# A change to a kernel

A Trainium2 kernel in Tile. Each change is traced through the code before it is run; then its result is given, and at the end why.

## The inputs

From the reference program:

~~~python
kernel_name = 'mk_cond_seq_d1_seqx_r2_4bd396'
~~~

The reference program's inputs, by name, type and shape:

~~~text
x: float32 [8, 1024, 512]
cond_1024: float32 [8, 512]
L0_cond_Wqkv: float32 [512, 1536]
L0_cond_Wproj: float32 [512, 512]
L0_cond_bproj: float32 [512]
L0_cond_W1: float32 [512, 2048]
L0_cond_b1: float32 [2048]
L0_cond_W2: float32 [2048, 512]
L0_cond_b2: float32 [512]
L0_cond_g1: float32 [512]
L0_cond_be1: float32 [512]
L0_cond_g2: float32 [512]
L0_cond_be2: float32 [512]
L0_cond_Wada: float32 [512, 3072]
L0_cond_bada: float32 [3072]
~~~

## The kernel

This version passes the check below.

~~~python
from contextlib import ExitStack
import concourse.bass as bass
import concourse.tile as tile
from concourse import mybir
from concourse.bass import ts
from concourse.masks import make_causal_mask, make_identity
from concourse._compat import with_exitstack
F32 = mybir.dt.float32
F32R = mybir.dt.float32r
AF = mybir.ActivationFunctionType
ALU = mybir.AluOpType
AX = mybir.AxisListType
PSUM = bass.MemoryType.PSUM
H = 16
EPS = 1e-5
MASKED = -1e30
@with_exitstack
def kernel_body(
    ctx: ExitStack,
    tc: tile.TileContext,
    x: bass.AP,
    cond: bass.AP,
    Wqkv: bass.AP,
    Wproj: bass.AP,
    bproj: bass.AP,
    W1: bass.AP,
    b1: bass.AP,
    W2: bass.AP,
    b2: bass.AP,
    g1: bass.AP,
    be1: bass.AP,
    g2: bass.AP,
    be2: bass.AP,
    Wada: bass.AP,
    bada: bass.AP,
    out: bass.AP,
):
    nc = tc.nc
    B, T, D = x.shape
    HD = W1.shape[1]
    P = 128
    hd = D // H
    scale = float(hd) ** -0.5
    TB = 512
    NTT = TB // P
    NHALF = T // TB
    NC = D // P
    NF = HD // P
    HPG = P // hd
    NMOD = 6 * NC
    NQ = HD // D
    const = ctx.enter_context(tc.tile_pool(name="const", bufs=1))
    wp = ctx.enter_context(tc.tile_pool(name="wp", bufs=4))
    kvp = ctx.enter_context(tc.tile_pool(name="kvp", bufs=3))
    act = ctx.enter_context(tc.tile_pool(name="act", bufs=2))
    xap = ctx.enter_context(tc.tile_pool(name="xap", bufs=NTT))
    xrp = ctx.enter_context(tc.tile_pool(name="xrp", bufs=NTT + 1))
    pp = ctx.enter_context(tc.tile_pool(name="pp", bufs=1))
    rowp = ctx.enter_context(tc.tile_pool(name="rowp", bufs=1))
    tmp = ctx.enter_context(tc.tile_pool(name="tmp", bufs=2))
    small = ctx.enter_context(tc.tile_pool(name="small", bufs=2))
    ps_st = ctx.enter_context(tc.tile_pool(name="ps_st", bufs=1, space=PSUM))
    ps_po = ctx.enter_context(tc.tile_pool(name="ps_po", bufs=1, space=PSUM))
    ps_l = ctx.enter_context(tc.tile_pool(name="ps_l", bufs=3, space=PSUM))
    ctx.enter_context(tc.manual_schedule())
    blocks = [(b, h) for b in range(B) for h in range(NHALF)]
    NB = len(blocks)
    MM = 853
    TR = 108
    def lin_bank(name):
        return ps_l.tile([P, TB], F32, tag="l", name=name)
    def copy(engine, dst, src):
        if engine is nc.scalar:
            nc.scalar.copy(dst, src)
        else:
            engine.tensor_copy(dst, src)
    def columns(w, i):
        return w[:, ts(i, D)].rearrange("(k p) n -> p k n", p=P)
    def rows_of(w, i):
        return w[ts(i, D), :].rearrange("(k p) n -> p k n", p=P)
    def mlp_steps(n):
        return [(kind, n, i) for kind, i in
                (("u", 0), ("u", 1), ("d", 0), ("u", 2), ("d", 1), ("u", 3), ("d", 2), ("d", 3))]
    def pre_steps(n):
        return [("at", n), ("k", n)], [("q", n), ("v", n)]
    plan = {-1: [("mod", 0), ("mod", 1), ("norm_columns_a",), ("load_xa", 1)]}
    plan[-1] += pre_steps(0)[0] + [("q", 0), ("norm_a", 1), ("v", 0)]
    for w in range(NB):
        steps = [("load_xa", w + 2)] if w + 2 < NB else []
        lead, rest = pre_steps(w + 1) if w + 1 < NB else ([], [])
        steps += lead
        if w == 0:
            steps += [("mod", i) for i in range(2, 6)] + [("other_columns",)]
        if w > 0:
            n = w - 1
            m = mlp_steps(n)
            steps.append(("load_xr", n))
            if blocks[n][1] == 0:
                steps.append(("rows", blocks[n][0], "a"))
            if w == NB - 1:
                steps += late[:3] + [("proj", n), late[3]]
            else:
                steps.append(("proj", n))
            steps += rest
            if blocks[n][1] == 0:
                steps.append(("rows", blocks[n][0], "m"))
            steps.append(("mt", n))
            if w < NB - 2:
                steps += m[:5] + ([("norm_a", w + 2)] if w + 2 < NB else []) + m[5:]
            elif w == NB - 2:
                steps += m[:4]
                late = m[4:]
            else:
                steps += m[:5]
                late = m[5:]
        else:
            steps += rest + [("norm_a", w + 2)]
        plan[w] = steps
    n = NB - 1
    plan[NB] = [("load_xr", n), late[0], ("proj", n)] + late[1:] + [("mt", n)] + mlp_steps(n)
    pieces = {
        "mod": lambda i: columns(Wada, i),
        "k": lambda n: columns(Wqkv, 1),
        "q": lambda n: columns(Wqkv, 0),
        "v": lambda n: columns(Wqkv, 2),
        "proj": lambda n: columns(Wproj, 0),
        "u": lambda n, i: columns(W1, i),
        "d": lambda n, i: rows_of(W2, i),
    }
    order = [
        pieces[step[0]](*step[1:])
        for w in range(-1, NB + 1)
        for step in plan[w]
        if step[0] in pieces
    ]
    costs = {"at": 16 * TR, "mt": 16 * TR, "rows": 16 * TR, "mod": 32 * TR}
    costs.update({kind: 16 * MM for kind in ("k", "q", "v", "proj", "u", "d")})
    def planned_time(w):
        return sum(costs.get(step[0], 0) for step in plan[w])
    ring = []
    taken = [0]
    def fetch(upto):
        while len(ring) < min(upto, len(order)):
            i = len(ring)
            piece = wp.tile([P, NC, D], F32, tag="w", name=f"w_{i}")
            nc.sync.dma_start(piece, order[i])
            ring.append(piece)
    def next_weight():
        i = taken[0]
        taken[0] += 1
        fetch(i + 4 if i == 0 else i + 3)
        return ring[i]
    cond_sb = tmp.tile([P, TB], F32, tag="y", name="cond_sb")[:B, :]
    nc.sync.dma_start(cond_sb, cond)
    vecs = [(g1, NC), (be1, NC), (g2, NC), (be2, NC), (bproj, NC), (b2, NC), (b1, NF), (bada, NMOD)]
    n_rows = sum(n for _, n in vecs)
    rows = tmp.tile([P, TB], F32, tag="y", name="rows")[:n_rows, :P]
    at, r0 = [], 0
    for v, n in vecs:
        nc.scalar.dma_start(rows[r0 : r0 + n, :], v.rearrange("(c p) -> c p", p=P))
        at.append(r0)
        r0 += n
    O_G1, O_BE1, O_G2, O_BE2, O_BPROJ, O_B2, O_B1, O_BADA = at
    def load_x(n, pool, tag):
        b, h = blocks[n]
        tiles = []
        for t in range(NTT):
            xt = pool.tile([P, D], F32, tag=tag, name=f"{tag}_{n}_{t}")
            nc.sync.dma_start(xt, x[b, h * TB + t * P : h * TB + (t + 1) * P, :])
            tiles.append(xt)
        return tiles
    x_pre = {0: load_x(0, xap, "xa")}
    fetch(4)
    ident = const.tile([P, P], F32, tag="ident", name="ident")
    make_identity(nc, ident)
    mask = const.tile([P, P], F32, tag="mask", name="mask")
    make_causal_mask(nc, mask, MASKED)
    eps = const.tile([P, 1], F32, tag="eps", name="eps")
    nc.gpsimd.memset(eps, EPS)
    ones = const.tile([P, P], F32, tag="ones", name="ones")
    nc.gpsimd.memset(ones, 1.0)
    ones_r = const.tile([P, P], F32R, tag="ones_r", name="ones_r")
    nc.vector.tensor_copy(ones_r, ones)
    mcols = []
    for i in range(2):
        mc = const.tile([P, NTT, P], F32, tag=f"mcols{i}", name=f"mcols{i}")
        nc.gpsimd.memset(mc, 0.0)
        mcols.append(mc)
    cond_act = tmp.tile([P, TB], F32, tag="top", name="cond_act", bufs=1)[:B, :]
    nc.scalar.activation(cond_act, cond_sb, AF.Silu)
    pc = lin_bank("pc")[:, : NC * B].rearrange("p (c b) -> p c b", b=B)
    for c in range(NC):
        nc.tensor.transpose(pc[:, c, :], cond_act[:, ts(c, P)], ident[:B, :B])
    condT = const.tile([P, NC, B], F32, tag="condT", name="condT")
    nc.vector.tensor_copy(condT, pc)
    pcols = lin_bank("pcols")[:, :n_rows]
    nc.tensor.transpose(pcols, rows, ident[:n_rows, :n_rows])
    cols = const.tile([P, n_rows], F32, tag="cols", name="cols")
    nc.vector.tensor_copy(cols, pcols)
    modT = const.tile([P, NMOD, B], F32, tag="modT", name="modT")
    def modulation(i):
        piece = next_weight()
        pm = lin_bank(f"pm_{i}")[:, : NC * B].rearrange("p (c b) -> p c b", b=B)
        for c in range(NC):
            for k in range(NC):
                nc.tensor.matmul(
                    pm[:, c, :],
                    piece[:, k, ts(c, P)],
                    condT[:, k, :],
                    start=(k == 0),
                    stop=(k == NC - 1),
                )
            yield 8 * TR
        nc.vector.tensor_tensor(
            modT[:, ts(i, NC), :],
            pm,
            cols[:, O_BADA + i * NC : O_BADA + (i + 1) * NC].unsqueeze(2).to_broadcast([P, NC, B]),
            ALU.add,
        )
    def spread(o):
        return cols[:, o : o + NC].unsqueeze(2).to_broadcast([P, NC, B])
    def norm_columns(name, shift_at, gain_at, o_g, o_b):
        gain = const.tile([P, NC, B], F32, tag=f"gain{name}", name=f"gain{name}")
        shift = const.tile([P, NC, B], F32, tag=f"shift{name}", name=f"shift{name}")
        one_plus = small.tile([P, NC, B], F32, tag="onep", name=f"onep{name}")
        nc.vector.tensor_scalar(one_plus, modT[:, ts(gain_at, NC), :], 1.0, None, ALU.add)
        nc.vector.tensor_tensor(gain, one_plus, spread(o_g), ALU.mult)
        nc.vector.tensor_tensor(shift, one_plus, spread(o_b), ALU.mult)
        nc.vector.tensor_tensor(shift, shift, modT[:, ts(shift_at, NC), :], ALU.add)
        return gain, shift
    def gate_columns(name, gate_at, o_b):
        gate = modT[:, ts(gate_at, NC), :]
        gated_bias = const.tile([P, NC, B], F32, tag=f"gb{name}", name=f"gb{name}")
        nc.vector.tensor_tensor(gated_bias, gate, spread(o_b), ALU.mult)
        return gate, gated_bias
    columns_of = {}
    gate_rows = {}
    def broadcast_row(col, b, name):
        pb = lin_bank(f"pb_{name}_{b}")
        for c in range(NC):
            nc.tensor.matmul(
                pb[:, ts(c, P)],
                col[:, c, b : b + 1].to_broadcast([P, P]),
                ident,
                start=True,
                stop=True,
            )
        row = rowp.tile([P, D], F32, tag=f"row{name}", name=f"row_{name}_{b}")
        nc.scalar.copy(row, pb)
        gate_rows[name] = row
    def gate_broadcasts(b, kind):
        for name in (f"g{kind}", f"gb{kind}"):
            broadcast_row(columns_of[name], b, name)
            yield 8 * TR
    excursions = []
    def excursion(job):
        excursions.append(job)
    def run_excursions(limit=None):
        n = len(excursions) if limit is None else min(limit, len(excursions))
        for _ in range(n):
            excursions.pop(0)()
    hats = {}
    def normalize(tiles, key):
        mv = small.tile([P, NTT, 2], F32, tag="mv", name=f"mv_{key}")
        for t, xt in enumerate(tiles):
            st = small.tile([P, nc.vector.BN_STATS_DIM], F32, tag="st", name=f"st_{key}_{t}")
            nc.vector.bn_stats(st, xt)
            nc.vector.bn_aggr(mv[:, t, :], st)
        def finish():
            rstd = small.tile([P, NTT], F32, tag="rstd", name=f"rstd_{key}")
            nc.scalar.activation(rstd, mv[:, :, 1], AF.Sqrt, bias=eps)
            nc.vector.reciprocal(rstd, rstd)
            got = []
            for t, xt in enumerate(tiles):
                xh = tmp.tile([P, D], F32, tag="hat", name=f"xh_{key}_{t}", bufs=NTT)
                nc.vector.tensor_scalar(
                    xh, xt, mv[:, t, 0:1], rstd[:, t : t + 1], ALU.subtract, ALU.mult
                )
                got.append(xh)
            hats[key] = got
        excursion(finish)
    def modulated(key, gain, shift, b):
        if key not in hats:
            run_excursions()
        got = hats.pop(key)
        xm = act.tile([P, NC, TB], F32, tag="xm", name=f"xm_{key}")
        xm_of[key] = xm
        for c in range(NC):
            pt = lin_bank(f"pt_{key}_{c}")
            for t in range(NTT):
                nc.tensor.transpose(pt[:, ts(t, P)], got[t][:, ts(c, P)], ident)
            yield NTT * TR
            if c % 2:
                nc.vector.tensor_scalar(
                    xm[:, c, :], pt, gain[:, c, b : b + 1], shift[:, c, b : b + 1], ALU.mult, ALU.add
                )
            else:
                nc.scalar.activation(
                    xm[:, c, :], pt, AF.Identity, bias=shift[:, c, b : b + 1], scale=gain[:, c, b : b + 1]
                )
    def accumulate(ps, pairs):
        for i, (lhsT, rhs) in enumerate(pairs):
            nc.tensor.matmul(ps, lhsT, rhs, start=(i == 0), stop=(i == len(pairs) - 1))
            yield MM
    qTs, kTs, vs = {}, {}, {}
    def project_T(xm, n, store, pool, tag):
        piece = next_weight()
        dst = pool.tile([P, NC, TB], F32, tag=tag, name=f"{tag}_{n}")
        store[n] = dst
        for c in range(NC):
            ps = lin_bank(f"p{tag}_{n}_{c}")
            yield from accumulate(ps, [(piece[:, k, ts(c, P)], xm[:, k, :]) for k in range(NC)])
            copy(nc.scalar if c % 2 else nc.vector, dst[:, c, :], ps)
    def project_v(xm, n):
        piece = next_weight()
        v = kvp.tile([P, NTT, D], F32, tag="v", name=f"v_{n}")
        vs[n] = v
        for t in range(NTT):
            ps = lin_bank(f"pv_{n}_{t}")
            yield from accumulate(ps, [(xm[:, k, ts(t, P)], piece[:, k, :]) for k in range(NC)])
            copy(nc.scalar if t % 2 else nc.vector, v[:, t, :], ps)
    residual = {}
    def project_out(n):
        piece = next_weight()
        attT = qTs.pop(n)
        tiles = residual[n]
        for xt in tiles:
            nc.gpsimd.tensor_tensor(xt, xt, gate_rows["gba"], ALU.add)
        for t, xt in enumerate(tiles):
            ps = lin_bank(f"pj_{n}_{t}")
            yield from accumulate(ps, [(attT[:, c, ts(t, P)], piece[:, c, :]) for c in range(NC)])
            y = tmp.tile([P, D], F32, tag="y", name=f"y_{n}_{t}")
            nc.vector.tensor_tensor(y, ps, gate_rows["ga"], ALU.mult)
            nc.vector.tensor_tensor(xt, xt, y, ALU.add)
        normalize(tiles, f"m{n}")
    xm_of, hTs, hidden = {}, {}, set()
    def up(n, q):
        piece = next_weight()
        xm = xm_of[f"m{n}"]
        hT = act.tile([P, NC, TB], F32, tag="hT", name=f"hT_{n}_{q}")
        hTs[n, q] = hT
        for i in range(NC):
            ps = lin_bank(f"ph_{n}_{q}_{i}")
            yield from accumulate(ps, [(piece[:, k, ts(i, P)], xm[:, k, :]) for k in range(NC)])
            f = q * NC + i
            nc.vector.tensor_scalar(hT[:, i, :], ps, cols[:, O_B1 + f : O_B1 + f + 1], None, ALU.add)
        def gelu():
            nc.scalar.activation(hT, hT, AF.Gelu)
            hidden.add((n, q))
        excursion(gelu)
    def down(n, q):
        if (n, q) not in hidden:
            run_excursions()
        b, h = blocks[n]
        piece = next_weight()
        hT = hTs.pop((n, q))
        for t, xt in enumerate(residual[n]):
            ps = lin_bank(f"pd_{n}_{q}_{t}")
            yield from accumulate(ps, [(hT[:, i, ts(t, P)], piece[:, i, :]) for i in range(NC)])
            y = tmp.tile([P, D], F32, tag="y", name=f"z_{n}_{q}_{t}")
            nc.vector.tensor_tensor(y, ps, gate_rows["gm"], ALU.mult)
            if q == 0:
                nc.gpsimd.tensor_tensor(xt, xt, gate_rows["gbm"], ALU.add)
            nc.gpsimd.tensor_tensor(xt, xt, y, ALU.add)
            if q == NQ - 1:
                nc.sync.dma_start(out[b, h * TB + t * P : h * TB + (t + 1) * P, :], xt)
    def perform(step):
        kind = step[0]
        if kind == "mod":
            yield from modulation(step[1])
        elif kind == "norm_columns_a":
            columns_of["a"] = norm_columns("a", 0, 1, O_G1, O_BE1)
        elif kind == "other_columns":
            columns_of["ga"], columns_of["gba"] = gate_columns("a", 2, O_BPROJ)
            columns_of["m"] = norm_columns("m", 3, 4, O_G2, O_BE2)
            columns_of["gm"], columns_of["gbm"] = gate_columns("m", 5, O_B2)
        elif kind == "load_xa":
            x_pre[step[1]] = load_x(step[1], xap, "xa")
        elif kind == "load_xr":
            n = step[1]
            residual[n] = load_x(n, xap, "xa") if n == NB - 2 else load_x(n, xrp, "xr")
        elif kind == "norm_a":
            normalize(x_pre.pop(step[1]), f"a{step[1]}")
        elif kind in ("at", "mt"):
            n = step[1]
            yield from modulated(f"{kind[0]}{n}", *columns_of[kind[0]], blocks[n][0])
        elif kind == "k":
            yield from project_T(xm_of[f"a{step[1]}"], step[1], kTs, kvp, "kT")
        elif kind == "q":
            yield from project_T(xm_of[f"a{step[1]}"], step[1], qTs, act, "qT")
        elif kind == "v":
            yield from project_v(xm_of[f"a{step[1]}"], step[1])
        elif kind == "rows":
            yield from gate_broadcasts(*step[1:])
        elif kind == "proj":
            yield from project_out(step[1])
        elif kind == "u":
            yield from up(*step[1:])
        elif kind == "d":
            yield from down(*step[1:])
    def linear(w):
        for step in plan[w]:
            yield from perform(step)
    stream = {"it": None, "spent": 0, "due": 0.0}
    def pull(until):
        while stream["it"] is not None and stream["spent"] < until:
            ns = next(stream["it"], None)
            if ns is None:
                stream["it"] = None
            else:
                stream["spent"] += ns
    def drain():
        pull(float("inf"))
    def width(k, h):
        i = k - h * NTT
        return TB - max(i, 0) * P
    groups = [(n, g) for n in range(NB) for g in range(NC)]
    def score_units(n, g):
        h = blocks[n][1]
        return [(n, g, qt, kh) for kh in range(h + 1) for qt in range(NTT)]
    units = [u for ng in groups for u in score_units(*ng)]
    first_unit, at_unit = {}, 0
    for ng in groups:
        first_unit[ng] = at_unit
        at_unit += len(score_units(*ng))
    unit_at = [0]
    maxima = {}
    rows_due = []
    m_rows = {}
    def keys_of(n, kh):
        return kTs[n - blocks[n][1] + kh]
    def scores(n, g, qt, kh):
        h = blocks[n][1]
        w = (qt + 1) * P if kh == h else TB
        if (n, g) not in maxima:
            maxima[n, g] = small.tile([P, 2, NTT, HPG], F32, tag="mx", name=f"mx_{n}_{g}")
        mx = maxima[n, g]
        sc = ps_st.tile([P, HPG, TB], F32, tag="st", name=f"sc_{n}_{g}_{qt}_{kh}")
        for j in range(HPG):
            r = slice(j * hd, (j + 1) * hd)
            nc.tensor.matmul(
                sc[:, j, :w],
                qTs[n][r, g, ts(qt, P)],
                keys_of(n, kh)[r, g, :w],
                start=True,
                stop=True,
            )
        if kh == h:
            nc.vector.tensor_tensor(
                sc[:, :, w - P : w],
                sc[:, :, w - P : w],
                mask.unsqueeze(1).to_broadcast([P, HPG, P]),
                ALU.add,
            )
        nc.vector.tensor_reduce(mx[:, kh, qt, :], sc[:, :, :w], axis=AX.X, op=ALU.max)
        if (kh, qt) == (h, NTT - 1):
            negate_maxima(n, g, h)
        return 400 + 2.1 * HPG * w / 4 + (700 if kh == h else 0)
    def negate_maxima(n, g, h):
        mx = maxima.pop((n, g))
        m = mx[:, 0, :, :]
        if h:
            nc.vector.tensor_tensor(m, m, mx[:, 1, :, :], ALU.max)
        mc = mcols[(n * NC + g) % 2]
        split = mc.rearrange("p t (j c) -> p t j c", c=hd)
        high, low = split[:, :, :, 0], split[:, :, :, 1]
        nc.vector.tensor_scalar(high.bitcast(F32R), m, -1.0, None, ALU.mult)
        nc.vector.scalar_tensor_tensor(low, m, -1.0, high, ALU.mult, ALU.subtract)
        rows_due.append((n, g, mc))
    def maxima_rows():
        while rows_due:
            n, g, mc = rows_due.pop(0)
            pm = lin_bank(f"pmx_{n}_{g}")
            for qt in range(NTT):
                nc.tensor.transpose(pm[:, ts(qt, P)], mc[:, qt, :], ident)
            row = tmp.tile([P, TB], F32R, tag="mrow", name=f"mrow_{n}_{g}")
            nc.scalar.copy(row, pm)
            m_rows[n, g] = row
    free_p = list(range(3))
    outs, totals = {}, {}
    def weights_T(n, g, k):
        h = blocks[n][1]
        w = width(k, h)
        q0 = TB - w
        kT = keys_of(n, k // NTT)
        qT = qTs[n]
        st = ps_st.tile([P, HPG, TB], F32, tag="st", name=f"st_{n}_{g}_{k}")
        for j in range(HPG):
            r = slice(j * hd, (j + 1) * hd)
            nc.tensor.matmul(
                st[:, j, :w], kT[r, g, ts(k % NTT, P)], qT[r, g, q0:], start=True, stop=False
            )
        row = m_rows[n, g]
        for j in range(HPG):
            r = slice(j * hd, (j + 1) * hd)
            nc.tensor.matmul(st[:, j, :w], ones_r[r, :], row[r, q0:], start=False, stop=True)
        slot = free_p.pop(0)
        pT = pp.tile([P, HPG, TB], F32, tag=f"p{slot}", name=f"pT_{n}_{g}_{k}")
        nc.scalar.activation(pT[:, :, :w], st[:, :, :w], AF.Exp, scale=scale)
        if k >= h * NTT:
            nc.gpsimd.affine_select(
                pT[:, :, :P],
                pT[:, :, :P],
                pattern=[[0, HPG], [1, P]],
                compare_op=ALU.is_ge,
                fill=0.0,
                base=0,
                channel_multiplier=-1,
            )
        return pT, slot
    def weigh(n, g, k, pT):
        h = blocks[n][1]
        last = (h + 1) * NTT - 1
        w = width(k, h)
        if k == 0:
            outs[n, g] = ps_po.tile([P, TB], F32, tag="o", name=f"po_{n}_{g}")
        po = outs[n, g]
        v = vs[n - h + k // NTT]
        for j in range(HPG):
            r = slice(j * hd, (j + 1) * hd)
            nc.tensor.matmul(
                po[r, TB - w :],
                v[:, k % NTT, g * P + j * hd : g * P + (j + 1) * hd],
                pT[:, j, :w],
                start=(k == 0),
                stop=(k == last),
                skip_group_check=True,
            )
    deferred = []
    def run_deferred(limit=None):
        for _ in range(len(deferred) if limit is None else min(limit, len(deferred))):
            deferred.pop(0)()
    def finish(n, g):
        acc, slot = totals.pop((n, g))
        ps = lin_bank(f"sums_{n}_{g}")
        for j in range(HPG):
            r = slice(j * hd, (j + 1) * hd)
            nc.tensor.matmul(ps[r, :], ones[:, :hd], acc[:, j, :], start=True, stop=True)
        free_p.append(slot)
        top = tmp.tile([P, TB], F32, tag="top", name=f"top_{n}_{g}", bufs=1)
        rec = tmp.tile([P, TB], F32, tag="rec", name=f"rec_{n}_{g}", bufs=1)
        nc.scalar.copy(rec, ps)
        nc.scalar.copy(top, outs.pop((n, g)))
        half = TB // 2
        def invert(i):
            part = rec[:, i * half : (i + 1) * half]
            nc.vector.reciprocal(part, part)
        def quotient():
            invert(1)
            nc.gpsimd.tensor_tensor(qTs[n][:, g, :], top, rec, ALU.mult)
        deferred.append(lambda: invert(0))
        deferred.append(quotient)
    def attend():
        previous = None
        for n in range(NB):
            h = blocks[n][1]
            n_slots = (h + 1) * NTT
            slots = []
            for g in range(NC):
                nxt = groups.index((n, g)) + 1
                for k in range(n_slots):
                    upto = len(units)
                    if nxt < len(groups):
                        lo, m = first_unit[groups[nxt]], len(score_units(*groups[nxt]))
                        upto = lo + min(m, -(-(k + 2) * m // n_slots))
                        if k == n_slots - 1 and nxt + 1 < len(groups):
                            upto += max(1, len(score_units(*groups[nxt + 1])) // n_slots)
                    slots.append((g, k, upto))
            at, needs = unit_at[0], 0.0
            for g, k, upto in slots:
                needs += exp_need(n, k)
                while at < upto:
                    needs += score_need(*units[at])
                    at += 1
            begin(n, planned_time(n) / needs)
            for g, k, upto in slots:
                pT, slot = weights_T(n, g, k)
                run_excursions(1)
                maxima_rows()
                gap(exp_need(n, k))
                if previous is not None:
                    close(*previous)
                if k > 0:
                    w = width(k, h)
                    acc = totals[n, g][0]
                    nc.gpsimd.tensor_tensor(
                        acc[:, :, TB - w :], acc[:, :, TB - w :], pT[:, :, :w], ALU.add
                    )
                previous = (n, g, k, pT, slot)
                while unit_at[0] < upto:
                    ns = score_need(*units[unit_at[0]])
                    next_scores()
                    run_deferred(1)
                    gap(ns / 2)
                    run_deferred(1)
                    gap(ns / 2)
            drain()
            run_deferred()
        close(*previous)
        run_deferred()
    def close(n, g, k, pT, slot):
        weigh(n, g, k, pT)
        if k == 0:
            totals[n, g] = (pT, slot)
        else:
            free_p.append(slot)
        if k == (blocks[n][1] + 1) * NTT - 1:
            finish(n, g)
    def next_scores():
        scores(*units[unit_at[0]])
        unit_at[0] += 1
    def begin(w, rate):
        stream["it"] = linear(w)
        stream["spent"] = 0
        stream["due"] = 0.0
        stream["rate"] = rate
    def gap(ns):
        stream["due"] += ns * stream["rate"]
        pull(stream["due"])
    def exp_need(n, k):
        return 450 + 1700 * width(k, blocks[n][1]) / TB - 850 * width(k, blocks[n][1]) / TB
    def score_need(n, g, qt, kh):
        h = blocks[n][1]
        w = (qt + 1) * P if kh == h else TB
        return 400 + 2100 * w / TB + (700 if kh == h else 0)
    normalize(x_pre.pop(0), "a0")
    run_excursions()
    begin(-1, 1.0)
    pull(planned_time(-1) - 16 * MM)
    run_excursions()
    for _ in range(NTT):
        ns = score_need(*units[unit_at[0]])
        next_scores()
        gap(0)
        pull(stream["spent"] + ns)
    maxima_rows()
    next_scores()
    drain()
    attend()
    begin(NB, 1.0)
    drain()
    run_excursions()
_INS = [
    "x",
    "cond_1024",
    "L0_cond_Wqkv",
    "L0_cond_Wproj",
    "L0_cond_bproj",
    "L0_cond_W1",
    "L0_cond_b1",
    "L0_cond_W2",
    "L0_cond_b2",
    "L0_cond_g1",
    "L0_cond_be1",
    "L0_cond_g2",
    "L0_cond_be2",
    "L0_cond_Wada",
    "L0_cond_bada",
]
_OUTS = [((8, 1024, 512), "float32")]
def kernel(**inputs):
    import numpy as _np
    import concourse.bacc as _bacc
    import concourse.tile as _tile
    from concourse import mybir as _mybir
    from concourse.bass_utils import run_bass_kernel_spmd as _run
    nc = _bacc.Bacc("TRN2", target_bir_lowering=False, num_devices=1)
    arrays, args = {}, []
    for name in _INS:
        a = _np.ascontiguousarray(inputs[name])
        arrays[f"in_{name}_dram"] = a
        args.append(
            nc.dram_tensor(
                f"in_{name}_dram", a.shape, _mybir.dt.from_np(a.dtype), kind="ExternalInput"
            ).ap()
        )
    for i, (shape, dtype) in enumerate(_OUTS):
        dt = _mybir.dt.from_np(_np.dtype(dtype))
        args.append(nc.dram_tensor(f"out_{i}_dram", shape, dt, kind="ExternalOutput").ap())
    with _tile.TileContext(nc) as tc:
        kernel_body(tc, *args)
    r = _run(nc, [arrays], core_ids=[0])
    got = tuple(r.results[0][f"out_{i}_dram"] for i in range(len(_OUTS)))
    return got[0]
~~~

## The check

Each version is built for the chip and then run in the instruction-level simulator with its race detector on. The run must end, and the outputs must be finite and agree with the reference within bounds. A version can fail by a data race, a semaphore race, a deadlock, NaN or inf, wrong values, a read of memory that it has not written, or a refusal by the build. The simulator fills memory that was never written with NaN and refuses most reads of bytes that still belong to an earlier tile. Tile gives a tile its slot at its first write; tiles of one tag take their slots in the order in which the code first writes them, while other ready work may be reordered; a deadlock over slots is found when the kernel is built.

## Change 1, to the kernel above

~~~diff
--- before.py
+++ after.py
@@ -74,6 +74,10 @@
             nc.scalar.copy(dst, src)
         else:
             engine.tensor_copy(dst, src)
+    def matmul(ps, lhsT, rhs, start, stop):
+        for j in range(HPG):
+            r = slice(j * hd, (j + 1) * hd)
+            nc.tensor.matmul(ps[r, :], lhsT[:, r], rhs, start=start, stop=stop)
     def columns(w, i):
         return w[:, ts(i, D)].rearrange("(k p) n -> p k n", p=P)
     def rows_of(w, i):
@@ -173,8 +177,9 @@
     fetch(4)
     ident = const.tile([P, P], F32, tag="ident", name="ident")
     make_identity(nc, ident)
-    mask = const.tile([P, P], F32, tag="mask", name="mask")
-    make_causal_mask(nc, mask, MASKED)
+    mask = const.tile([P, 2 * P], F32, tag="mask", name="mask")
+    for i in range(2):
+        make_causal_mask(nc, mask[:, ts(i, P)], MASKED)
     eps = const.tile([P, 1], F32, tag="eps", name="eps")
     nc.gpsimd.memset(eps, EPS)
     ones = const.tile([P, P], F32, tag="ones", name="ones")
@@ -203,13 +208,7 @@
         pm = lin_bank(f"pm_{i}")[:, : NC * B].rearrange("p (c b) -> p c b", b=B)
         for c in range(NC):
             for k in range(NC):
-                nc.tensor.matmul(
-                    pm[:, c, :],
-                    piece[:, k, ts(c, P)],
-                    condT[:, k, :],
-                    start=(k == 0),
-                    stop=(k == NC - 1),
-                )
+                matmul(pm[:, c, :], piece[:, k, ts(c, P)], condT[:, k, :], k == 0, k == NC - 1)
             yield 8 * TR
         nc.vector.tensor_tensor(
             modT[:, ts(i, NC), :],
@@ -238,13 +237,7 @@
     def broadcast_row(col, b, name):
         pb = lin_bank(f"pb_{name}_{b}")
         for c in range(NC):
-            nc.tensor.matmul(
-                pb[:, ts(c, P)],
-                col[:, c, b : b + 1].to_broadcast([P, P]),
-                ident,
-                start=True,
-                stop=True,
-            )
+            matmul(pb[:, ts(c, P)], col[:, c, b : b + 1].to_broadcast([P, P]), ident, True, True)
         row = rowp.tile([P, D], F32, tag=f"row{name}", name=f"row_{name}_{b}")
         nc.scalar.copy(row, pb)
         gate_rows[name] = row
@@ -300,7 +293,7 @@
                 )
     def accumulate(ps, pairs):
         for i, (lhsT, rhs) in enumerate(pairs):
-            nc.tensor.matmul(ps, lhsT, rhs, start=(i == 0), stop=(i == len(pairs) - 1))
+            matmul(ps, lhsT, rhs, i == 0, i == len(pairs) - 1)
             yield MM
     qTs, kTs, vs = {}, {}, {}
     def project_T(xm, n, store, pool, tag):
@@ -411,13 +404,29 @@
                 stream["spent"] += ns
     def drain():
         pull(float("inf"))
-    def width(k, h):
-        i = k - h * NTT
-        return TB - max(i, 0) * P
+    TRIANGLE = [[0], [1, 3], [2]]
     groups = [(n, g) for n in range(NB) for g in range(NC)]
     def score_units(n, g):
         h = blocks[n][1]
-        return [(n, g, qt, kh) for kh in range(h + 1) for qt in range(NTT)]
+        whole = [[(qt, kh, 0, TB)] for kh in range(h) for qt in range(NTT)]
+        for tri in TRIANGLE:
+            parts, at = [], 0
+            for i in tri:
+                w = TB - i * P
+                parts.append((NTT - 1 - i, h, at, w))
+                at += w
+            whole.append(parts)
+        return [(n, g, parts) for parts in whole]
+    def weight_units(n):
+        h = blocks[n][1]
+        whole = [[(k, 0, TB)] for k in range(h * NTT)]
+        for tri in TRIANGLE:
+            parts, at = [], 0
+            for i in tri:
+                parts.append((h * NTT + i, at, TB - i * P))
+                at += TB - i * P
+            whole.append(parts)
+        return whole
     units = [u for ng in groups for u in score_units(*ng)]
     first_unit, at_unit = {}, 0
     for ng in groups:
@@ -429,33 +438,38 @@
     m_rows = {}
     def keys_of(n, kh):
         return kTs[n - blocks[n][1] + kh]
-    def scores(n, g, qt, kh):
+    def scores(n, g, parts):
         h = blocks[n][1]
-        w = (qt + 1) * P if kh == h else TB
         if (n, g) not in maxima:
             maxima[n, g] = small.tile([P, 2, NTT, HPG], F32, tag="mx", name=f"mx_{n}_{g}")
         mx = maxima[n, g]
-        sc = ps_st.tile([P, HPG, TB], F32, tag="st", name=f"sc_{n}_{g}_{qt}_{kh}")
-        for j in range(HPG):
-            r = slice(j * hd, (j + 1) * hd)
-            nc.tensor.matmul(
-                sc[:, j, :w],
-                qTs[n][r, g, ts(qt, P)],
-                keys_of(n, kh)[r, g, :w],
-                start=True,
-                stop=True,
-            )
-        if kh == h:
+        sc = ps_st.tile([P, HPG, TB], F32, tag="st", name=f"sc_{n}_{g}_{parts[0][0]}_{parts[0][1]}")
+        for qt, kh, c0, w in parts:
+            for j in range(HPG):
+                r = slice(j * hd, (j + 1) * hd)
+                nc.tensor.matmul(
+                    sc[:, j, c0 : c0 + w],
+                    qTs[n][r, g, ts(qt, P)],
+                    keys_of(n, kh)[r, g, :w],
+                    start=True,
+                    stop=True,
+                    skip_group_check=True,
+                )
+        if parts[0][1] == h:
+            first, span = parts[0][3] - P, len(parts) * P
+            diagonal = sc[:, :, first : first + span]
             nc.vector.tensor_tensor(
-                sc[:, :, w - P : w],
-                sc[:, :, w - P : w],
-                mask.unsqueeze(1).to_broadcast([P, HPG, P]),
+                diagonal,
+                diagonal,
+                mask[:, :span].unsqueeze(1).to_broadcast([P, HPG, span]),
                 ALU.add,
             )
-        nc.vector.tensor_reduce(mx[:, kh, qt, :], sc[:, :, :w], axis=AX.X, op=ALU.max)
-        if (kh, qt) == (h, NTT - 1):
+        for qt, kh, c0, w in parts:
+            nc.vector.tensor_reduce(
+                mx[:, kh, qt, :], sc[:, :, c0 : c0 + w], axis=AX.X, op=ALU.max
+            )
+        if units[unit_at[0] + 1 :] == [] or units[unit_at[0] + 1][:2] != (n, g):
             negate_maxima(n, g, h)
-        return 400 + 2.1 * HPG * w / 4 + (700 if kh == h else 0)
     def negate_maxima(n, g, h):
         mx = maxima.pop((n, g))
         m = mx[:, 0, :, :]
@@ -472,60 +486,74 @@
             n, g, mc = rows_due.pop(0)
             pm = lin_bank(f"pmx_{n}_{g}")
             for qt in range(NTT):
-                nc.tensor.transpose(pm[:, ts(qt, P)], mc[:, qt, :], ident)
+                matmul(pm[:, ts(qt, P)], mc[:, qt, :], ident, True, True)
             row = tmp.tile([P, TB], F32R, tag="mrow", name=f"mrow_{n}_{g}")
             nc.scalar.copy(row, pm)
             m_rows[n, g] = row
     free_p = list(range(3))
     outs, totals = {}, {}
-    def weights_T(n, g, k):
+    def weights_T(n, g, parts):
         h = blocks[n][1]
-        w = width(k, h)
-        q0 = TB - w
-        kT = keys_of(n, k // NTT)
         qT = qTs[n]
-        st = ps_st.tile([P, HPG, TB], F32, tag="st", name=f"st_{n}_{g}_{k}")
-        for j in range(HPG):
-            r = slice(j * hd, (j + 1) * hd)
-            nc.tensor.matmul(
-                st[:, j, :w], kT[r, g, ts(k % NTT, P)], qT[r, g, q0:], start=True, stop=False
-            )
         row = m_rows[n, g]
-        for j in range(HPG):
-            r = slice(j * hd, (j + 1) * hd)
-            nc.tensor.matmul(st[:, j, :w], ones_r[r, :], row[r, q0:], start=False, stop=True)
+        st = ps_st.tile([P, HPG, TB], F32, tag="st", name=f"st_{n}_{g}_{parts[0][0]}")
+        for k, c0, w in parts:
+            kT = keys_of(n, k // NTT)
+            for j in range(HPG):
+                r = slice(j * hd, (j + 1) * hd)
+                nc.tensor.matmul(
+                    st[:, j, c0 : c0 + w],
+                    kT[r, g, ts(k % NTT, P)],
+                    qT[r, g, TB - w :],
+                    start=True,
+                    stop=False,
+                    skip_group_check=True,
+                )
+        for k, c0, w in parts:
+            for j in range(HPG):
+                r = slice(j * hd, (j + 1) * hd)
+                nc.tensor.matmul(
+                    st[:, j, c0 : c0 + w],
+                    ones_r[r, :],
+                    row[r, TB - w :],
+                    start=False,
+                    stop=True,
+                    skip_group_check=True,
+                )
         slot = free_p.pop(0)
-        pT = pp.tile([P, HPG, TB], F32, tag=f"p{slot}", name=f"pT_{n}_{g}_{k}")
-        nc.scalar.activation(pT[:, :, :w], st[:, :, :w], AF.Exp, scale=scale)
-        if k >= h * NTT:
-            nc.gpsimd.affine_select(
-                pT[:, :, :P],
-                pT[:, :, :P],
-                pattern=[[0, HPG], [1, P]],
-                compare_op=ALU.is_ge,
-                fill=0.0,
-                base=0,
-                channel_multiplier=-1,
-            )
+        pT = pp.tile([P, HPG, TB], F32, tag=f"p{slot}", name=f"pT_{n}_{g}_{parts[0][0]}")
+        used = parts[-1][1] + parts[-1][2]
+        nc.scalar.activation(pT[:, :, :used], st[:, :, :used], AF.Exp, scale=scale)
+        if parts[0][0] >= h * NTT:
+            for _, c0, _ in parts:
+                diagonal = pT[:, :, c0 : c0 + P]
+                nc.gpsimd.affine_select(
+                    diagonal,
+                    diagonal,
+                    pattern=[[0, HPG], [1, P]],
+                    compare_op=ALU.is_ge,
+                    fill=0.0,
+                    base=0,
+                    channel_multiplier=-1,
+                )
         return pT, slot
-    def weigh(n, g, k, pT):
+    def weigh(n, g, parts, pT, last):
         h = blocks[n][1]
-        last = (h + 1) * NTT - 1
-        w = width(k, h)
-        if k == 0:
+        if parts[0][0] == 0:
             outs[n, g] = ps_po.tile([P, TB], F32, tag="o", name=f"po_{n}_{g}")
         po = outs[n, g]
-        v = vs[n - h + k // NTT]
-        for j in range(HPG):
-            r = slice(j * hd, (j + 1) * hd)
-            nc.tensor.matmul(
-                po[r, TB - w :],
-                v[:, k % NTT, g * P + j * hd : g * P + (j + 1) * hd],
-                pT[:, j, :w],
-                start=(k == 0),
-                stop=(k == last),
-                skip_group_check=True,
-            )
+        for k, c0, w in parts:
+            v = vs[n - h + k // NTT]
+            for j in range(HPG):
+                r = slice(j * hd, (j + 1) * hd)
+                nc.tensor.matmul(
+                    po[r, TB - w :],
+                    v[:, k % NTT, g * P + j * hd : g * P + (j + 1) * hd],
+                    pT[:, j, c0 : c0 + w],
+                    start=(k == 0),
+                    stop=last,
+                    skip_group_check=True,
+                )
     deferred = []
     def run_deferred(limit=None):
         for _ in range(len(deferred) if limit is None else min(limit, len(deferred))):
@@ -554,7 +582,8 @@
         previous = None
         for n in range(NB):
             h = blocks[n][1]
-            n_slots = (h + 1) * NTT
+            t_units = weight_units(n)
+            n_slots = len(t_units)
             slots = []
             for g in range(NC):
                 nxt = groups.index((n, g)) + 1
@@ -568,25 +597,25 @@
                     slots.append((g, k, upto))
             at, needs = unit_at[0], 0.0
             for g, k, upto in slots:
-                needs += exp_need(n, k)
+                needs += exp_need(t_units[k])
                 while at < upto:
                     needs += score_need(*units[at])
                     at += 1
             begin(n, planned_time(n) / needs)
             for g, k, upto in slots:
-                pT, slot = weights_T(n, g, k)
+                parts = t_units[k]
+                pT, slot = weights_T(n, g, parts)
                 run_excursions(1)
                 maxima_rows()
-                gap(exp_need(n, k))
+                gap(exp_need(parts))
                 if previous is not None:
                     close(*previous)
                 if k > 0:
-                    w = width(k, h)
                     acc = totals[n, g][0]
-                    nc.gpsimd.tensor_tensor(
-                        acc[:, :, TB - w :], acc[:, :, TB - w :], pT[:, :, :w], ALU.add
-                    )
-                previous = (n, g, k, pT, slot)
+                    for _, c0, w in parts:
+                        into = acc[:, :, TB - w :]
+                        nc.gpsimd.tensor_tensor(into, into, pT[:, :, c0 : c0 + w], ALU.add)
+                previous = (n, g, parts, pT, slot, k == n_slots - 1)
                 while unit_at[0] < upto:
                     ns = score_need(*units[unit_at[0]])
                     next_scores()
@@ -598,13 +627,13 @@
             run_deferred()
         close(*previous)
         run_deferred()
-    def close(n, g, k, pT, slot):
-        weigh(n, g, k, pT)
-        if k == 0:
+    def close(n, g, parts, pT, slot, last):
+        weigh(n, g, parts, pT, last)
+        if parts[0][0] == 0:
             totals[n, g] = (pT, slot)
         else:
             free_p.append(slot)
-        if k == (blocks[n][1] + 1) * NTT - 1:
+        if last:
             finish(n, g)
     def next_scores():
         scores(*units[unit_at[0]])
@@ -617,18 +646,18 @@
     def gap(ns):
         stream["due"] += ns * stream["rate"]
         pull(stream["due"])
-    def exp_need(n, k):
-        return 450 + 1700 * width(k, blocks[n][1]) / TB - 850 * width(k, blocks[n][1]) / TB
-    def score_need(n, g, qt, kh):
-        h = blocks[n][1]
-        w = (qt + 1) * P if kh == h else TB
-        return 400 + 2100 * w / TB + (700 if kh == h else 0)
+    def exp_need(parts):
+        used = parts[-1][1] + parts[-1][2]
+        return 450 + 850 * used / TB
+    def score_need(n, g, parts):
+        ns = 300 + sum(100 + 2100 * w / TB for _, _, _, w in parts)
+        return ns + (150 + 550 * len(parts) if parts[0][1] == blocks[n][1] else 0)
     normalize(x_pre.pop(0), "a0")
     run_excursions()
     begin(-1, 1.0)
     pull(planned_time(-1) - 16 * MM)
     run_excursions()
-    for _ in range(NTT):
+    for _ in range(len(TRIANGLE)):
         ns = score_need(*units[unit_at[0]])
         next_scores()
         gap(0)
~~~

### Trace

1. Hunks in order.
 - New helper `matmul`: four 32-column tiles `ps[r, :]` from `lhsT[:, r]`. It is used in `modulation`, `broadcast_row`, `accumulate` and `maxima_rows` (`ps_l` banks).
 - `mask` becomes [128, 256], filled twice.
 - `width` goes. `TRIANGLE`, the new `score_units` and `weight_units` pack diagonal tiles as [0], [1, 3], [2].
 - `scores`: several parts in one `st` tile, one mask add, reductions per part, and a new test for `negate_maxima`.
 - `weights_T`: the q·k matmuls of all parts, then the `ones_r` matmuls of all parts; exp over `used`; an `affine_select` per part. `weigh` takes offsets `c0`.
 - `attend`, `close`, `exp_need`, `score_need` and the prelude: 3 slots per group instead of 4 when h=0 (7 instead of 8 when h=1), with new weights that pace the linear stream.

2. Sizes: B=8, T=1024, D=512, hd=32, HPG=4, NC=4, NTT=4, TB=512, NB=16. One `st` tile is four banks, one per j.

3. Helper. The output of tile j is partitions 32j..32j+31 with K=128, the form `finish` already uses. In `accumulate`, four groups are open in one bank on four different quadrants. By the Trainium skill's PSUM page a start clears bank × written quadrants, so they are independent. The group check is not printed; by that rule there is nothing to object to.

4. `maxima_rows`: `mc[:, qt, r].T @ ident` is the transpose of those columns. Each value is multiplied by 1 and added to zeros. `mc` was memset over its whole tile, so no unwritten column is read. Closed.

5. `scores` columns. [1, 3] gives parts (2, h, 0, 384) and (0, h, 384, 128). `first` = 256 and `span` = 256, covering 256:384 (diagonal of qt 2) and 384:512 (diagonal of qt 0). [0] masks 384:512 and [2] masks 128:256. The second start clears bits but leaves the first part's finished data. Values are right.

6. `negate_maxima` runs when the next unit belongs to another group; `unit_at` is advanced after `scores`, so index +1 is the next unit. `m_rows`: with h=0 the next group's units end at k=1 (`lo + 3`), and `maxima_rows` runs at k=2, before the next k=0. With 7 units over 3 slots, k=1 gives ceil(21/3)=7; with 3 over 7, k=5 gives 3. Closed.

7. `free_p`: k=0 takes A, k=1 takes B, closing k=0 keeps A as total, k=2 takes C, closing k=1 frees B. The next group's k=0 takes B, then C and A return. No pop finds it empty.

8. `weights_T` on [1, 3], h=0. Bank j receives a start on 0:384 (k=1), then a start on 384:512 (k=3), both M=128. The second start clears the bits of the whole 2 KiB bank in all four quadrants. Does the later `ones_r` matmul with `start=False` on 0:384 still add? Its bits are clear, so by the same page it overwrites. Scores of k=1 are replaced by the negated maxima. `skip_group_check=True` silences the check. The exp of that is finite, hence wrong weights for one key tile per group. Fault one: wrong values, at the end.

9. Pacing. Is `qTs[1]` written before the first score unit of block 1 reads it? `plan[0]` costs: at 1728, k 13648, four mods 13824, q 13648, v 13648; total 56496. The q step starts after 29200 spent. Its chunk 0 is copied to `dst[:, 0, :]` only when the generator resumes after the fourth yield, at 32612.

10. New needs. The exps of a group are 1300 + 1300 + 875 = 3475. Diagonal units cost 3200, 3850, 2150 (sum 9200); whole units cost 2500. `attend` begins with `unit_at` = 3 + 1 = 4.
 - g=0: upto 5, 6, 7: units 4, 5, 6 = 9200.
 - g=1: upto 8, 9, 10: 9200.
 - g=2: k=0 upto 11, k=1 upto 12: 3850 + 2150 = 6000. At k=2, `upto += max(1, 7 // 3)` gives 14: units 12 and 13, the first two of group (1, 0).
 - g=3: upto 17, 19, 21.
 Total: exps 13900; units 24400 + 10000 (12..15) + 9200 (16..18) + 5000 (19, 20) = 48600; sum 62500. Rate = 56496/62500 = 0.9039.

11. When unit 12 is emitted, the gaps issued are three groups' exps, 10425, and units 4..11, 24400: 34825. Due = 31480. `pull` goes from 29200 through 30053 and 30906 to 31759 and stops. Three matmuls of q chunk 0 are emitted. `store[n] = dst` has run, so no KeyError arises, but no `copy` into `qT_1` has been issued.

12. `next_scores()` comes before that unit's own `gap`, so unit 12 emits matmuls with `qTs[1][r, 0, ts(0, P)]`. Does an excursion or drain emit the copy earlier? `run_excursions(1)` runs only normalize and gelu jobs, and `drain()` comes after all slots of n=0. Nothing does.

13. The same count on the old code as a test of the method: exps 3925 and diagonal units 9650 per group, start at unit 5. Before unit 16: 11775 + 27325 = 39100. Total 15700 + 51975 = 67675. Due = 39100/67675 × 56496 = 32641, above 32612, so the generator resumes and emits the copy. The old code passes by 29 ns of budget; the new one falls short by 1132. The disagreement is therefore real and comes from the new weights.

14. Consequence: the matmul reads a `qT` tile whose first write comes later in program order. Tile orders a read after earlier writes only, and the tile has no slot yet. `qT_0` took one of the two slots; the other was never written. This is a read of never-written memory, whether the tracer or the simulator reports it.

15. Rest. `weigh` k=0 starts the whole `po` row at full width, and later parts add. The accumulations into `acc` use matching widths. `pT` columns up to `used` are written by the exp. Closed.

16. Ranking: the read of `qT_1` before any write is fixed by the emission order on every schedule, and is met at build or early in the run, in block 0. The overwritten scores of step 8 would show only when outputs are compared. The forecast is a failure on the unwritten read, with wrong values as the second candidate.

Verdict before the run: it reads memory that it has not written, or goes out of bounds (chance of passing: 2 in 100).

### Result

The version read memory that it had not written, or went out of bounds.

~~~text
RuntimeError: Attempt to read data for sbuf tensor qT_1_1366 (id: 97) accessed memory that's uninitialized
~~~

## Trying a fix

Steps 11 to 14 found it: qT_1_1366 (id 97) is the qT_1 whose chunk-0 copy waits at 32612 while unit 12 comes at due 31480. Scores must wait for their own chunks. Step 8's second start in the bank is mended too.

~~~diff
--- before.py
+++ after.py
@@ -297,4 +297,5 @@
             yield MM
     qTs, kTs, vs = {}, {}, {}
+    written = set()
     def project_T(xm, n, store, pool, tag):
         piece = next_weight()
@@ -305,4 +306,5 @@
             yield from accumulate(ps, [(piece[:, k, ts(c, P)], xm[:, k, :]) for k in range(NC)])
             copy(nc.scalar if c % 2 else nc.vector, dst[:, c, :], ps)
+            written.add((tag, n, c))
     def project_v(xm, n):
         piece = next_weight()
@@ -510,5 +512,4 @@
                     skip_group_check=True,
                 )
-        for k, c0, w in parts:
             for j in range(HPG):
                 r = slice(j * hd, (j + 1) * hd)
@@ -637,4 +638,7 @@
             finish(n, g)
     def next_scores():
+        n, g, _ = units[unit_at[0]]
+        while stream["it"] is not None and not {("kT", n, g), ("qT", n, g)} <= written:
+            pull(stream["spent"] + 1)
         scores(*units[unit_at[0]])
         unit_at[0] += 1
~~~

Every score unit now follows the copies of its kT and qT chunks, whatever the rate. Only the interleaving with attention moves; the order inside the linear stream stays, and proj still follows the deferred quotients. In weights_T each part closes its sum before the next part's start clears the bits, so k=1 keeps its scores. The remaining risk is a slot or pacing fault elsewhere in the repacked groups, which the recount of slots and free_p did not show. Chance of passing: 85 in 100.

The patched version passed the check.

The patched version passed, so the unwritten read is gone and the packed groups agree with the reference; it was not run on a chip. The wait on `written` cures the first fault without over-ordering. It asks for the unit's own `qT` chunk and for the `kT` chunk of the same block. A unit with kh=0 in an h=1 block reads the previous block's `kT` instead, but the extra condition adds no wait there, because the plan puts the k step before the q step. It gives up some even spacing, since the linear stream is pulled ahead of its budget. The `weights_T` hunk was not run alone, so its need rests on the written-bits rule.

## Why change 1 failed

The rule comes from the code and the message: a read emitted before the tile's first write has nothing to wait for, so no schedule holds it back. Before the change only the pacing kept the order, by 29 of budget. A chip would also read stale bytes there. They enter only the softmax maxima of one query tile, so the damage depends on those bytes (not run).

The trace in hindsight. The forecast was right. Steps 9 to 12 decided it, and step 13's recount of the old schedule explains why the original passed. The first result settles that a program was built and that the simulator refused the read, which step 14 left open. Step 13 names only the new weights as the source of the shortfall, which is too narrow. With the old costs summed over the packed tiles, the due at unit 12 is 37525/66100 × 56496 = 32073, still below 32612, so the packing alone also falls short. The comparison of outputs that would show step 8's fault was not reached. By the Trainium skill's PSUM page it is real: the start at column 384 clears the bits of 0:384, so the `ones_r` matmul overwrites k=1's scores. The patched version lacks it because each part's `ones_r` matmuls come before the next part's start. Step 3 and step 8's "silences the check" rested on a group check that is not printed.

To carry over. When a change alters unit counts or cost weights that pace interleaved emission, recompute at each first cross-block read whether the producer's write, and not just its matmuls, has already been emitted. When two accumulating parts are packed into one PSUM bank, check which later start clears the first part's bits.
